# A change to a kernel

A Trainium2 kernel in raw Bass. Each change is traced through the code before it is run; then its result is given, and at the end why.

## The inputs

From the reference program:

~~~python
kernel_name = 'mk_adj_ffn_d1_adj_r2_de0453'
_drawn_inputs = setup_inputs
def setup_inputs(seed: int=0):
    np.random.seed(seed)
    _w = jnp.asarray
    def _rec_inputs():
        import jax
        import jax.numpy as jnp
        _gk = jax.random.key(seed)
        x = -0.000929 + 1 * jax.random.normal(jax.random.fold_in(_gk, 1), (128, 64, 256), jnp.float32)
        _a = jax.random.bernoulli(jax.random.fold_in(_gk, 2), 0.0625, (64, 64))
        adj = _a.astype(jnp.int32)
        return (x, adj)
    x, adj = _rec_inputs()
    def _L0_gnn_setup():
        import jax, jax.numpy as jnp
        import numpy as np
        B, K, DIN, DOUT = (32, 64, 256, 256)
        key = jax.random.key(seed)
        k1, k2, k3, k4 = jax.random.split(key, 4)
        x = jax.random.normal(k1, (B, K, DIN), dtype=jnp.float32)
        adj = jax.random.randint(k2, (K, K), 0, 2, dtype=jnp.int32)
        W = jax.random.normal(k3, (DOUT, 2 * DIN), dtype=jnp.float32) * 0.02
        b = jax.random.normal(k4, (DOUT,), dtype=jnp.float32) * 0.02
        return {'x': x, 'adj': adj, 'W': W, 'b': b}
    _L0_gnn_all = _L0_gnn_setup()
    _L0_gnn_in = {k: v for k, v in _L0_gnn_all.items() if k in ('W', 'b')}
    del _L0_gnn_all
    def _L0_ffn_setup():
        import jax, jax.numpy as jnp
        import numpy as np
        NUM_EXPERTS = 8
        TOP_K = 2
        key = jax.random.key(seed)
        ks = jax.random.split(key, 5)
        B, N, E, H, X = (8, 1024, 256, 384, NUM_EXPERTS)
        s_in = 0.02
        return {'x': jax.random.normal(ks[0], (B, N, E), dtype=jnp.float32), 'Wg': jax.random.normal(ks[1], (E, X), dtype=jnp.float32) * s_in, 'bg': jnp.zeros((X,), dtype=jnp.float32), 'W1': jax.random.normal(ks[2], (X, E, H), dtype=jnp.float32) * (1.0 / np.sqrt(E)), 'b1': jnp.zeros((X, H), dtype=jnp.float32), 'W2': jax.random.normal(ks[3], (X, H, E), dtype=jnp.float32) * (1.0 / np.sqrt(H)), 'b2': jnp.zeros((X, E), dtype=jnp.float32)}
    _L0_ffn_all = _L0_ffn_setup()
    _L0_ffn_in = {k: v for k, v in _L0_ffn_all.items() if k in ('Wg', 'bg', 'W1', 'b1', 'W2', 'b2')}
    del _L0_ffn_all
    return {'x': x, 'adj': adj, 'L0_gnn_W': _L0_gnn_in['W'], 'L0_gnn_b': _L0_gnn_in['b'], 'L0_ffn_Wg': _L0_ffn_in['Wg'], 'L0_ffn_bg': _L0_ffn_in['bg'], 'L0_ffn_W1': _L0_ffn_in['W1'], 'L0_ffn_b1': _L0_ffn_in['b1'], 'L0_ffn_W2': _L0_ffn_in['W2'], 'L0_ffn_b2': _L0_ffn_in['b2']}
def setup_inputs(seed=0):
    import zlib
    import numpy as np
    out = dict(_drawn_inputs(seed))
    spreads = {'L0_ffn_bg': (0.0, 0.1), 'L0_ffn_b1': (0.0, 0.324), 'L0_ffn_b2': (0.0, 0.1)}
    factors = {}
    for name, (base, spread) in spreads.items():
        noise = np.random.default_rng([zlib.crc32(name.encode()), seed]).standard_normal(out[name].shape)
        drawn = base * np.exp(spread * noise) if base else spread * noise
        out[name] = jnp.asarray(drawn.astype(out[name].dtype))
    for name, factor in factors.items():
        out[name] = (out[name] * factor).astype(out[name].dtype)
    return out
~~~

## The kernel

This version passes the check below. Parts that the changes do not touch are left out, as marked.

~~~python
def build(nc, x, adj, adj_t, gnn_wt, gnn_b, wg, bg, w1, b1_t, w2, b2, consts_f, consts_h, out):
    from contextlib import ExitStack
    import concourse.bass as bass
    from concourse import mybir
    F32, F16, BF16 = mybir.dt.float32, mybir.dt.float16, mybir.dt.bfloat16
    I32, U32 = mybir.dt.int32, mybir.dt.uint32
    ALU = mybir.AluOpType
    ACT = mybir.ActivationFunctionType
    AX_X = mybir.AxisListType.X
    ds = bass.ds
    P = 128
    B, NODES, D = x.shape
    TOKENS = B * NODES
    TILES = TOKENS // P
    EXPERTS, _, H = w1.shape
    GROUP = 4
    GROUPS = TILES // GROUP
    DC, HC = D // P, H // P
    EPS = 1e-5
    X_SCALE = 256.0
    W_SCALE = 1024.0
    H_SCALE = 64.0
    OUT_SCALE = H_SCALE * W_SCALE
    BLOCK = 256
    HALVES = BLOCK // P
    LIST_ROWS = TOKENS + BLOCK
    BLOCKS = 2 * TOKENS // BLOCK + EXPERTS
    ZERO_LIST = EXPERTS * LIST_ROWS
    ROWS = ZERO_LIST + BLOCK
    TAIL = 16
    ROW32 = D + TAIL
    ROW16 = 2 * ROW32
    RING = 4 * GROUP
    WCOLS = DC * H
    BRING = 4
    WRING = 4
    WSPARE = 8
    AHEAD = 7
    col = 0
    cols = {}
    for name, n in (("ident", P), ("iota", 2 * GROUP * EXPERTS), ("list_start", GROUP * EXPERTS),
                    ("token", TILES), ("mask", 3), ("mask3", 1), ("block_row", BLOCKS), ("block", BLOCKS),
                    ("whole", EXPERTS * (TOKENS // BLOCK)), ("zero", EXPERTS), ("spare", HALVES), ("landed", BLOCKS),
                    ("euler", GROUP), ("eps", 1)):
        cols[name] = (col, n)
        col += n
    NCF = col
    lists = nc.dram_tensor("lists", [ROWS, ROW32], I32).ap()
    lists16 = lists.bitcast(F16)
    with ExitStack() as ctx:
        def sb(name, shape, dt):
            return ctx.enter_context(nc.sbuf_tensor(name, shape, dt))
        leads = []
        def sem(name, lead=0):
            semaphore = ctx.enter_context(nc.semaphore(name))
            if lead:
                leads.append((semaphore, lead))
            return semaphore
        def lead_of(semaphore):
            return sum(lead for other, lead in leads if other is semaphore)
        bank = [ctx.enter_context(nc.psum_tensor(f"bank{i}", [P, 512], F32)) for i in range(8)]
# ... lines 62 to 67 left out
        X = sb("X", [P, TILES * D], F32)
        cf = sb("cf", [P, NCF], F32)
        ch = sb("ch", [P, 2 * P], F16)
        def const(name):
            a, n = cols[name]
            return cf[:, a:a + n]
# ... lines 74 to 104 left out
        row = sb("row", [P, RING * ROW32], I32)
        row16 = row[:, :].bitcast(F16)
        row_f = row[:, :].bitcast(F32)
# ... lines 108 to 112 left out
        chose2 = sb("chose2", [P, GROUP * 2 * EXPERTS], F32)
        chose = sb("chose", [P, GROUP * EXPERTS], F16)
        chose_g = sb("chose_g", [P, EXPERTS], F32)
        before = sb("before", [P, EXPERTS], F16)
# ... lines 117 to 121 left out
        ge = sb("ge", [P, GROUP], F32)
        gd = sb("gd", [P, GROUP], F32)
        gates = sb("gates", [P, GROUP * 2], F32)
        gate2 = sb("gate2", [P, GROUP * 2 * EXPERTS], F32)
# ... lines 126 to 137 left out
        skip = sb("skip", [P, EXPERTS], F32)
        passed = sb("passed", [P, BLOCKS * EXPERTS], F32)
        skipped = sb("skipped", [P, BLOCKS * EXPERTS], F32)
        owner_f = sb("owner_f", [P, BLOCKS], F32)
        start_f = sb("start_f", [P, 2 * BLOCKS], F32)
        owner = sb("owner", [P, BLOCKS], I32)
        weights_at = sb("weights_at", [P, BLOCKS], I32)
        start = sb("start", [P, BLOCKS], I32)
        list_end = sb("list_end", [P, EXPERTS], I32)
        zeros = sb("zeros", [P, HALVES * ROW32], I32)
        changes = sb("changes", [P, 3 * BLOCKS], F32)
        landed = sb("landed", [P, BLOCKS], I32)
        XCOLS = 2 * DC * BLOCK
        xT = X[:, 0:BRING * XCOLS // 2].bitcast(F16)
        tail = sb("tail", [P, BRING * HALVES * TAIL], I32)
        tail_f = tail[:, :].bitcast(F32)
        HCOLS = 2 * HC * BLOCK
        hf = w_in[:, 0:HCOLS]
        hh = w_in[:, HCOLS:HCOLS + HCOLS // 2].bitcast(F16)
        hl = w_in[:, HCOLS + HCOLS // 2:2 * HCOLS].bitcast(F16)
# ... lines 158 to 165 left out
        s_g0 = sem("s_g0")
        s_gate = sem("s_gate")
        s_tails = sem("s_tails", lead=4)
# ... lines 169 to 203 left out
        s_chose = sem("s_chose", lead=3)
# ... lines 205 to 217 left out
        s_tab = sem("s_tab")
        s_tables = sem("s_tables")
        s_pad = sem("s_pad")
# ... lines 221 to 236 left out
        N_CONST = 6
        def in_loop(s):
            return not isinstance(s, int)
        def has(s, g):
            return in_loop(s) or 0 <= g < GROUPS
        def has_tile(s, t):
            return in_loop(s) or 0 <= t < TILES
        def wait(eng, semaphore, value):
            if not isinstance(value, int) or value > 0:
                eng.wait_ge(semaphore, value + lead_of(semaphore))
        def give_leads(eng, *semaphores):
            for semaphore in semaphores:
                eng.sem_inc(semaphore, lead_of(semaphore))
        def apart(eng, s):
            if in_loop(s):
                eng.sem_inc(s_apart, 1)
        def ring(g):
            return (g % (RING // GROUP)) * GROUP
        block = ctx.enter_context(nc.Block())
        @block.sync
        def _(sp):
            sp.dma_start(X3[:, 0:GROUP, :], x_dram[:, 0:GROUP, :]).then_inc(s_x, 16)
            w1_dram = w1.rearrange("x (c p) h -> p x c h", p=P)
            w2_dram = w2.rearrange("x (c p) h -> p x c h", p=P)
            def w_load(k):
                e, which = k % EXPERTS, k // EXPERTS
                src = (w1_dram, w2_dram)[which][:, e]
                wait(sp, s_wl, k - len(matrix_at) + 1)
                sp.dma_start(matrix_at[k % len(matrix_at)].rearrange("p (c h) -> p c h", h=src.shape[2]),
                             src).then_inc(s_w[k % len(matrix_at)], 16)
            def x_load(g):
                sp.wait_ge(s_x, 16 * g)
                sp.dma_start(X3[:, g * GROUP:(g + 1) * GROUP, :],
                             x_dram[:, g * GROUP:(g + 1) * GROUP, :]).then_inc(s_x, 16)
# ... lines 271 to 275 left out
            def transposes(g):
                wait(sp, s_x1, GROUP * (g + 1))
                sp.dma_start(out_dram[:, ds(g * GROUP, GROUP), :],
                             X3[:, ds(g * GROUP, GROUP), :]).then_inc(s_out, 16)
                for j in range(GROUP):
                    t = g * GROUP + j
                    sp.wait_ge(s_lo2, t + 1)
                    apart(sp, g)
                    wait(sp, s_sp, t - GROUP + 1)
                    apart(sp, g)
                    sp.dma_start_transpose(
                        gT[:, j * 2 * D:(j + 1) * 2 * D].rearrange("p (c t) -> p c t", t=P),
                        row16[:, ds((ring(g) + j) * ROW16, 2 * D)]).then_inc(s_gT[j], 16)
            def load_and_transpose(g):
                sp.wait_ge(s_x, (g + AHEAD) * 16)
                sp.dma_start(X3[:, ds((g + AHEAD) * GROUP, GROUP), :],
                             x_dram[:, ds((g + AHEAD) * GROUP, GROUP), :]).then_inc(s_x, 16)
                transposes(g)
# ... lines 294 to 296 left out
            with sp.Fori(2, GROUPS - AHEAD) as g:
                load_and_transpose(g)
            with sp.Fori(GROUPS - AHEAD, GROUPS) as g:
                transposes(g)
            sp.wait_ge(s_zeros, 2)
            sp.wait_ge(s_tables, 1)
            for e in range(EXPERTS):
                r = sp.value_load(list_end[0:1, e:e + 1], min_val=0, max_val=ROWS - BLOCK)
                sp.dma_start(lists[ds(r, BLOCK), :].rearrange("(p h) c -> p (h c)", h=HALVES),
                             zeros[:, :]).then_inc(s_pad, 16)
            sp.dma_start(lists[ZERO_LIST:ROWS, :].rearrange("(p h) c -> p (h c)", h=HALVES),
                         zeros[:, :]).then_inc(s_pad, 16)
            sp.wait_ge(s_pad, 16 * (EXPERTS + 1))
            sp.wait_ge(s_listed, 1)
            sp.wait_ge(s_tables, 2)
            sp.wait_ge(s_out, 16 * GROUPS)
            def load_rows(n, i):
                b = BRING * n + i
                r = sp.value_load(start[0:1, ds(b, 1)], min_val=0, max_val=ROWS - BLOCK)
                wait(sp, s_hp, HC * (b - BRING + 1))
                sp.dma_start_transpose(
                    xT[:, i * XCOLS:(i + 1) * XCOLS].rearrange("p (c t) -> p c t", t=BLOCK),
                    lists16[ds(r, BLOCK), 0:2 * D]).then_inc(s_xT[i], 16)
            def load_tail(n, i):
                b = BRING * n + i
                r = sp.value_load(start[0:1, ds(b, 1)], min_val=0, max_val=ROWS - BLOCK)
                if in_loop(n):
                    sp.wait_ge(s_part[i % 2], 16 * HALVES * (2 * n - 1 + i // 2))
                sp.dma_start(tail[:, i * HALVES * TAIL:(i + 1) * HALVES * TAIL]
                             .rearrange("p (h c) -> p h c", c=TAIL),
                             lists[ds(r, BLOCK), D:ROW32].rearrange("(h p) c -> p h c", p=P)
                             ).then_inc(s_tail[i], 16)
# ... lines 329 to 341 left out
            for i in range(BRING):
                if i < 2:
                    load_rows(last, i + 2)
                sp.wait_ge(s_part[i % 2], 16 * HALVES * (2 * last - 1 + i // 2))
                load_tail(last, i)
        @block.gpsimd
        def _(pool):
            nc.gpsimd.memset(adjt_i[:, :], 0).then_inc(s_adjz, 1)
            give_leads(pool, s_tails, s_ge)
            pool.wait_ge(s_adjz, 1)
# ... lines 352 to 356 left out
            pool.dma_start(b2s[:, :], b2.rearrange("x e -> (x e)").partition_broadcast(P)).then_inc(s_b12, 16)
            nc.gpsimd.memset(zeros[:, :], 0).then_inc(s_zeros, 1)
            row3 = row[:, :].rearrange("p (t c) -> p t c", c=ROW32)
            nc.gpsimd.memset(row3[:, :, D + 1 + EXPERTS:ROW32], 0)
            pool.wait_ge(s_const, 16 * N_CONST)
            pool.wait_ge(s_zeros, 1)
            nc.gpsimd.tensor_copy(zeros[:, :].rearrange("p (h c) -> p h c", c=ROW32)[:, :, D],
                                  const("spare")).then_inc(s_zeros, 1)
            m = const("mask")
            nc.gpsimd.tensor_copy(bpart[:, 0:D], bb[:, :]).then_inc(s_bias, 1)
            pool.wait_ge(s_bias, 1)
            nc.gpsimd.tensor_tensor(brest[:, 0:D], bb[:, :], bpart[:, 0:D], ALU.subtract).then_inc(s_bias, 1)
            pool.wait_ge(s_bias, 2)
            nc.gpsimd.tensor_copy(bpart[:, D:2 * D], brest[:, 0:D]).then_inc(s_bias, 1)
            pool.wait_ge(s_bias, 3)
            nc.gpsimd.tensor_tensor(brest[:, D:2 * D], brest[:, 0:D], bpart[:, D:2 * D],
                                    ALU.subtract).then_inc(s_bias, 1)
            pool.wait_ge(s_bias, 4)
            nc.gpsimd.tensor_copy(bpart[:, 2 * D:3 * D], brest[:, D:2 * D]).then_inc(s_bias, 1)
            pool.wait_ge(s_bias, 5)
            nc.gpsimd.tensor_scalar(bmask[:, 0:D], bpart[:, 0:D], m[:, 0:1], 1.0, ALU.mult, ALU.mult)
            nc.gpsimd.tensor_scalar(bmask[:, D:2 * D], bpart[:, D:2 * D], m[:, 1:2], 1.0,
                                    ALU.mult, ALU.mult).then_inc(s_bias, 1)
            pool.wait_ge(s_bias, 6)
            nc.gpsimd.tensor_tensor(bmask[:, 0:D], bmask[:, 0:D], bmask[:, D:2 * D], ALU.add).then_inc(s_bias, 1)
            pool.wait_ge(s_bias, 7)
            nc.gpsimd.tensor_scalar(bmask[:, D:2 * D], bpart[:, 2 * D:3 * D], m[:, 2:3], 1.0,
                                    ALU.mult, ALU.mult).then_inc(s_bias, 1)
            pool.wait_ge(s_bias, 8)
            nc.gpsimd.tensor_tensor(bias_rows[:, :], bmask[:, 0:D], bmask[:, D:2 * D], ALU.add).then_inc(s_bias, 1)
            for k in range(2 * EXPERTS):
                e, which = k % EXPERTS, k // EXPERTS
# ... lines 389 to 391 left out
                pool.wait_ge(s_w[k % len(matrix_at)], 16 * (k // len(matrix_at) + 1))
                wait(pool, s_wl, k)
                nc.gpsimd.tensor_scalar(w_sc[:, :], matrix, W_SCALE, 1.0,
                                        ALU.mult, ALU.mult).then_inc(s_wsc, 1)
                pool.wait_ge(s_wsc, k + 1)
                pool.wait_ge(s_wh, k + 1)
                nc.gpsimd.tensor_tensor(lo, w_sc[:, :], hi, ALU.subtract).then_inc(s_wl, 1)
            def exponentials(g):
                wait(pool, s_g0, g)
                pool.wait_ge(s_gap, g + 1)
                nc.gpsimd.tensor_tensor(ge[:, :], const("euler"), gap[:, ds(g * GROUP, GROUP)],
                                        ALU.pow).then_inc(s_ge, 1)
            def tails(g, k):
                n = EXPERTS
                first = k * GROUP * ROW32
                span = slice(first, first + GROUP * ROW32)
                nc.gpsimd.tensor_copy(row[:, span].rearrange("p (t c) -> p t c", c=ROW32)[:, :, D],
                                      cf[:, ds(g * GROUP + cols["token"][0], GROUP)])
                pool.wait_ge(s_g0, g + 1)
                nc.gpsimd.tensor_tensor(gates[:, GROUP:2 * GROUP], gates[:, 0:GROUP], ge[:, :],
                                        ALU.mult).then_inc(s_gate, 1)
                wait(pool, s_chose, g + 1)
                pool.wait_ge(s_gate, 2 * g + 1)
                g4 = gate2[:, :].rearrange("p (t r e) -> p t r e", r=2, e=n)
                nc.gpsimd.tensor_tensor(g4, chose2[:, :].rearrange("p (t r e) -> p t r e", r=2, e=n),
                                        gates[:, :].rearrange("p (r t) -> p t r", r=2).unsqueeze(3)
                                        .to_broadcast([P, GROUP, 2, n]), ALU.mult).then_inc(s_gate, 1)
                pool.wait_ge(s_gate, 2 * g + 2)
                nc.gpsimd.tensor_tensor(
                    row_f[:, span].rearrange("p (t c) -> p t c", c=ROW32)[:, :, D + 1:D + 1 + n],
                    g4[:, :, 0, :], g4[:, :, 1, :], ALU.add).then_inc(s_tails, 1)
            def scatters(g, k, half):
                if half == 0:
                    wait(pool, s_tails, g + 1)
                    apart(pool, g)
                    pool.wait_ge(s_place, g + 1)
                    apart(pool, g)
                for j in range(half * GROUP // 2, (half + 1) * GROUP // 2):
                    slot = k * GROUP + j
                    for r in range(2):
                        pool.indirect_dma_start(
                            out=lists,
                            out_offset=bass.IndirectOffsetOnAxis(
                                ap=place[:, 2 * slot + r:2 * slot + r + 1], axis=0),
                            in_=row[:, slot * ROW32:(slot + 1) * ROW32], in_offset=None,
                        ).then_inc(s_scat[k], 16)
            NR = RING // GROUP
            PER = 16 * 2 * GROUP
            def scattered(n, k):
                pool.wait_ge(s_scat[k], PER * (n + 1))
                pool.sem_inc(s_free, 1)
            def turn(g, k, before_this, last=False):
                scatters(g, k, 0)
                if before_this is not None:
                    scattered(before_this, (k - 1) % NR)
                if not last:
                    exponentials(g + 1)
                scatters(g, k, 1)
                if not last:
                    tails(g + 1, (k + 1) % NR)
            exponentials(0)
            tails(0, 0)
            for k in range(NR):
                turn(k, k, 0 if k else None)
            with pool.Fori(1, GROUPS // NR - 1) as n:
                for k in range(NR):
                    turn(n * NR + k, k, n if k else n - 1)
            n = GROUPS // NR - 1
            for k in range(NR):
                turn(n * NR + k, k, n if k else n - 1, last=k == NR - 1)
            pool.wait_ge(s_scat[NR - 1], PER * (GROUPS // NR))
            pool.sem_inc(s_listed, 1)
            pool.dma_start(out[TOKENS:TOKENS + BLOCK, :].rearrange("(p h) d -> p h d", h=HALVES),
                           zeros[:, :].bitcast(F32).rearrange("p (h c) -> p h c", c=ROW32)[:, :, 0:D]
                           ).then_inc(s_spare, 16)
            pool.wait_ge(s_spare, 16)
            pool.wait_ge(s_out, 16 * GROUPS)
            pool.wait_ge(s_tables, 3)
            def add_results(n, i):
                b, k = BRING * n + i, i % 2
                if in_loop(n):
                    before = pool.value_load(landed[0:1, ds(b, 1)], min_val=1, max_val=16 * HALVES * BLOCKS)
                else:
                    before = 16 * HALVES * ((b + 1) // 2)
                pool.wait_ge(s_tail[i], 16 * (n + 1))
                wait(pool, s_part[1 - k], before)
                apart(pool, n)
                pool.wait_ge(s_y, HALVES * (b + 1))
                apart(pool, n)
                for h in range(HALVES):
                    at = (i * HALVES + h) * TAIL
                    pool.indirect_dma_start(
                        out=out,
                        out_offset=bass.IndirectOffsetOnAxis(ap=tail[:, at:at + 1], axis=0),
                        in_=y[:, (k * HALVES + h) * D:(k * HALVES + h + 1) * D], in_offset=None,
                        compute_op=ALU.add, bounds_check=TOKENS + BLOCK - 1,
                    ).then_inc(s_part[k], 16)
            for i in range(BRING):
                add_results(0, i)
            with pool.Fori(1, BLOCKS // BRING) as n:
                for i in range(BRING):
                    add_results(n, i)
            for k in range(2):
                pool.wait_ge(s_part[k], 16 * HALVES * (BLOCKS // 2))
        @block.scalar
        def _(act):
            act.dma_start(cf[:, :], consts_f).then_inc(s_const, 16)
            act.dma_start(ch[:, :], consts_h).then_inc(s_const, 16)
            act.dma_start(gw[:, :].rearrange("p (c o) -> p c o", o=D),
# ... lines 501 to 505 left out
            def step(s, j):
                tau = GROUP * s + j
                if has_tile(s, tau):
                    k = j
                    src = X[:, ds(tau * D, D)]
                    wait(act, s_nm1, s + 1)
                    wait(act, s_lo1, tau - 3)
                    wait(act, s_nbp, tau - 3)
                    nc.scalar.activation(xf1[:, k * D:(k + 1) * D], src, ACT.Identity,
                                         bias=nm1[:, ds(tau, 1)], scale=rs1[:, ds(tau, 1)])
                    nc.scalar.activation(xn1[:, k * 2 * D:k * 2 * D + D], src, ACT.Identity,
                                         bias=nm1[:, ds(tau, 1)], scale=rs1[:, ds(tau, 1)]).then_inc(s_hi1, 1)
                if has_tile(s, tau - 3):
                    k = (j + 1) % 2
                    act.wait_ge(s_nbp, tau - 2)
                    wait(act, s_gnn, tau - 4)
                    nc.scalar.activation(z[:, k * 2 * D:(k + 1) * 2 * D], ps_nb[k][:, :], ACT.Copy,
                                         scale=1.0 / X_SCALE).then_inc(s_z, 1)
                if has_tile(s, tau - 11):
# ... lines 525 to 527 left out
                    src = X[:, ds(t * D, D)]
                    wait(act, s_nm2, g + 1)
                    wait(act, s_lo2, t - 1)
                    wait(act, s_free, g - RING // GROUP + 1)
                    nc.scalar.activation(xf2[:, k * D:(k + 1) * D], src, ACT.Identity,
                                         bias=nm2[:, ds(t, 1)], scale=rs2[:, ds(t, 1)])
                    nc.scalar.activation(row16[:, ds((ring(g) + jj) * ROW16, D)], src, ACT.Identity,
                                         bias=nm2[:, ds(t, 1)], scale=rs2[:, ds(t, 1)]).then_inc(s_hi2, 1)
                for when, g, mv, sd, mv_ready, sd_ready in ((0, s + 1, mv1, sd1, s_mv1, s_sd1),
                                                            (1, s - 2, mv2, sd2, s_mv2, s_sd2)):
                    if j == when and has(s, g):
                        wait(act, mv_ready, g + 1)
                        nc.scalar.activation(sd[:, :], mv[:, 1:2 * GROUP:2], ACT.Sqrt,
                                             bias=const("eps"), scale=1.0 / X_SCALE ** 2).then_inc(sd_ready, 1)
# ... lines 542 to 553 left out
            def gelus(b, k):
                act.reg_load(experts[k], owner[0:1, ds(b, 1)])
                e = act.snap(experts[k], donate=False, min_val=0, max_val=EXPERTS - 1)
                for c in range(HC):
                    act.wait_ge(s_hp, HC * b + c + 1)
                    wait(act, s_hl, HC * (b - 2) + c + 1)
                    a = (k * HC + c) * BLOCK
                    nc.scalar.activation(hf[:, a:a + BLOCK], ps_h[k][c][:, 0:BLOCK], ACT.Gelu,
                                         bias=b1s[:, ds(e * HC + c, 1)],
                                         scale=1.0 / (X_SCALE * W_SCALE)).then_inc(s_gelu, 1)
            def weigh(n, i):
                b, k = BRING * n + i, i % 2
                e = act.snap(experts[k], donate=False, min_val=0, max_val=EXPERTS - 1)
                act.wait_ge(s_tail[i], 16 * (n + 1))
                wait(act, s_part[k], 16 * HALVES * (2 * n + i // 2))
                act.wait_ge(s_yp, b + 1)
                for h in range(HALVES):
                    nc.scalar.activation(
                        y[:, (k * HALVES + h) * D:(k * HALVES + h + 1) * D], ps_y[k][:, h * D:(h + 1) * D],
                        ACT.Identity, bias=const("zero")[:, 0:1],
                        scale=tail_f[:, ds(e + ((i * HALVES + h) * TAIL + 1), 1)]).then_inc(s_y0, 1)
# ... lines 575 to 657 left out
            def owner_weights(b, k):
                pe.reg_load(w_at[k], weights_at[0:1, ds(b, 1)])
            def base(k):
                return pe.snap(w_at[k], donate=False, min_val=0, max_val=(EXPERTS - 1) * WCOLS)
# ... lines 662 to 703 left out
        def _(dve):
# ... lines 705 to 707 left out
            def set_up():
# ... lines 709 to 716 left out
                NW = DC * EXPERTS
# ... lines 718 to 724 left out
                v.tensor_scalar(deg_rows[:, :], ps_place[:, 0:P], const("mask3"), None, ALU.mult).then_inc(s_deg, 1)
            def cut_weights(k):
                e, which = k % EXPERTS, k // EXPERTS
                dve.wait_ge(s_w[k % len(matrix_at)], 16 * (k // len(matrix_at) + 1))
                v.tensor_scalar((w1h, w2h)[which][:, e * WCOLS:(e + 1) * WCOLS], matrix_at[k % len(matrix_at)],
                                W_SCALE, None, ALU.mult).then_inc(s_wh, 1)
            def inverse(g, sd, rs, sd_ready, rs_ready, now):
                dve.wait_ge(sd_ready, now)
                v.reciprocal(rs[:, ds(g * GROUP, GROUP)], sd[:, :]).then_inc(rs_ready, 1)
            def shifts(g, mv, rs, nm, rs_ready, nm_ready, now):
                dve.wait_ge(rs_ready, now)
                v.scalar_tensor_tensor(
                    out=nm[:, ds(g * GROUP, GROUP)], in0=mv[:, 0:2 * GROUP:2], scalar=-1.0,
                    in1=rs[:, ds(g * GROUP, GROUP)], op0=ALU.mult, op1=ALU.mult).then_inc(nm_ready, 1)
            def aggregate(g, stat, mv, bn_ready, bn_now, mv_ready, nm_ready, now):
                if in_loop(now) or now > 0:
                    dve.wait_ge(nm_ready, now)
                dve.wait_ge(bn_ready, bn_now)
                apart(dve, g)
                for i in range(GROUP):
                    last = v.bn_aggr(mv[:, 2 * i:2 * i + 2], stat[:, 6 * i:6 * i + 6])
                last.then_inc(mv_ready, 1)
            def step(s, j, ahead):
# ... lines 748 to 776 left out
                if has_tile(s, tau - 5):
                    k = (j + 1) % 2
                    xt = X[:, ds((tau - 5) * D, D)]
                    dve.wait_ge(s_gnn, now)
                    v.tensor_tensor(xt, ps_gnn[k][:, 0:D], xt, ALU.add).then_inc(s_x1, 1)
                if j == 0 and has(s, s - 5):
                    best_gates(slot)
# ... lines 784 to 791 left out
                if has_tile(s, tau + 8):
# ... lines 793 to 795 left out
                    if jj == 0:
                        wait(dve, s_mv1, ahead)
                        apart(dve, s)
                    v.bn_stats(stat1[:, jj * 6:jj * 6 + 6], X[:, ds((tau + 8) * D, D)]).then_inc(s_bn1, 1)
# ... lines 800 to 817 left out
                    shifts(s - 2, mv2, rs2, nm2, s_rs2, s_nm2, slot)
                if has_tile(s, tau - 12):
                    g, k = s - 3, j % 2
                    a = (ring(g) + j) * ROW16
                    dve.wait_ge(s_hi2, now)
                    v.tensor_tensor(row16[:, ds(a + D, D)], xf2[:, k * D:(k + 1) * D],
                                    row16[:, ds(a, D)], ALU.subtract).then_inc(s_lo2, 1)
                if choosing:
                    either(s - 4, slot)
                if j == 3 and has(s, s + 2):
                    aggregate(s + 2, stat1, mv1, s_bn1, GROUP * (s + 3), s_mv1, s_nm1, ahead)
                if j == 0 and has(s, s - 2):
                    aggregate(s - 2, stat2, mv2, s_bn2, now, s_mv2, s_nm2, slot)
            n = EXPERTS
            def best_scores(g, slot):
                dve.wait_ge(s_score, slot)
                apart(dve, g)
                for i in range(GROUP):
                    last = v.max(best[:, 8 * i:8 * i + 8], score[:, n * i:n * (i + 1)])
                last.then_inc(s_best, 1)
            def best_indices(g, slot):
                dve.wait_ge(s_best, slot)
                apart(dve, g)
                for i in range(GROUP):
                    last = v.max_index(best_i[:, 8 * i:8 * i + 8], best[:, 8 * i:8 * i + 8],
                                       score[:, n * i:n * (i + 1)])
                last.then_inc(s_best_i, 1)
            def indices_as_floats(g, slot):
                b3 = best[:, :].rearrange("p (t k) -> p t k", k=8)
                v.tensor_tensor(gap[:, ds(g * GROUP, GROUP)], b3[:, :, 1], b3[:, :, 0],
                                ALU.subtract).then_inc(s_gap, 1)
                dve.wait_ge(s_best_i, slot)
                v.tensor_copy(best_f[:, :].rearrange("p (t r) -> p t r", r=2),
                              best_i[:, :].rearrange("p (t k) -> p t k", k=8)[:, :, 0:2]).then_inc(s_best_f, 1)
            def one_hot(g, slot):
                dve.wait_ge(s_best_f, slot)
                dve.wait_ge(s_tails, slot)
                v.tensor_tensor(chose2[:, :].rearrange("p (q e) -> p q e", e=n),
                                const("iota").rearrange("p (q e) -> p q e", e=n),
                                best_f[:, :].unsqueeze(2).to_broadcast([P, 2 * GROUP, n]),
                                ALU.is_equal).then_inc(s_chose2, 1)
            def either(g, slot):
                dve.wait_ge(s_chose2, slot)
                c4 = chose2[:, :].rearrange("p (t r e) -> p t r e", r=2, e=n)
                v.tensor_tensor(chose[:, :].rearrange("p (t e) -> p t e", e=n),
                                c4[:, :, 0, :], c4[:, :, 1, :], ALU.add).then_inc(s_chose, 1)
            def group_counts(g, slot):
                dve.wait_ge(s_chose, slot)
                v.tensor_reduce(chose_g[:, :], chose[:, :].rearrange("p (t e) -> p e t", e=n),
                                AX_X, ALU.add).then_inc(s_chose_g, 1)
            def gate_divisors(slot):
                dve.wait_ge(s_ge, slot)
                v.tensor_scalar(gd[:, :], ge[:, :], 1.0, OUT_SCALE, ALU.add, ALU.mult).then_inc(s_gd, 1)
            def best_gates(slot):
                dve.wait_ge(s_gd, slot)
                v.reciprocal(gates[:, 0:GROUP], gd[:, :]).then_inc(s_g0, 1)
            def expert_places(slot):
                dve.wait_ge(s_pp, slot)
                v.tensor_tensor(place_e[:, :], ps_place[:, 0:GROUP * n], const("list_start"),
                                ALU.add).then_inc(s_place_e, 1)
            def add_counts(slot):
                dve.wait_ge(s_chose_g, slot)
                v.tensor_tensor(before[:, :], before[:, :], chose_g[:, :], ALU.add)
            def chosen_places(slot):
                dve.wait_ge(s_place_e, slot)
                v.tensor_tensor(place2[:, :].rearrange("p (t r e) -> p t r e", r=2, e=n),
                                chose2[:, :].rearrange("p (t r e) -> p t r e", r=2, e=n),
                                place_e[:, :].rearrange("p (t e) -> p t e", e=n).unsqueeze(2)
                                .to_broadcast([P, GROUP, 2, n]), ALU.mult).then_inc(s_place2, 1)
            def sum_places(slot):
                dve.wait_ge(s_place2, slot)
                v.tensor_reduce(place_f[:, :], place2[:, :].rearrange("p (q e) -> p q e", e=n), AX_X,
                                ALU.add).then_inc(s_place_f, 1)
            def write_places(g, slot):
                dve.wait_ge(s_place_f, slot)
                v.tensor_copy(place[:, ds(2 * ring(g), 2 * GROUP)], place_f[:, :]).then_inc(s_place, 1)
# ... lines 894 to 909 left out
            dve.wait_ge(s_b12, 32)
            v.tensor_scalar(b2s[:, :], b2s[:, :], OUT_SCALE, None, ALU.mult).then_inc(s_b2, 1)
            dve.wait_ge(s_b2, 1)
            most = TOKENS // BLOCK
            dve.wait_ge(s_cntp, 1)
            v.tensor_copy(count[:, :], ps_place[:, 0:n]).then_inc(s_tab, 1)
            dve.wait_ge(s_tab, 1)
            v.tensor_tensor(list_end[:, :], count[:, :], const("list_start")[:, 0:n], ALU.add).then_inc(s_tables, 1)
            v.tensor_tensor(full[:, :].rearrange("p (e k) -> p e k", k=most),
                            count[:, :].unsqueeze(2).to_broadcast([P, n, most]),
                            const("whole").rearrange("p (e k) -> p e k", k=most), ALU.is_gt).then_inc(s_tab, 1)
            dve.wait_ge(s_tab, 2)
            v.tensor_reduce(nblk[:, :], full[:, :].rearrange("p (e k) -> p e k", k=most), AX_X,
                            ALU.add).then_inc(s_tab, 1)
            dve.wait_ge(s_tab, 3)
            v.tensor_tensor_scan(cum[:, :], nblk[:, :], const("zero"), 0.0, ALU.add, ALU.add).then_inc(s_tab, 1)
            v.tensor_scalar(skip[:, :], nblk[:, :], -float(BLOCK), float(LIST_ROWS), ALU.mult,
                            ALU.add).then_inc(s_tab, 1)
            dve.wait_ge(s_tab, 5)
            p3 = passed[:, :].rearrange("p (b e) -> p b e", e=n)
            v.tensor_tensor(p3, cum[:, :].unsqueeze(1).to_broadcast([P, BLOCKS, n]),
                            const("block").unsqueeze(2).to_broadcast([P, BLOCKS, n]),
                            ALU.is_le).then_inc(s_tab, 1)
            dve.wait_ge(s_tab, 6)
            v.tensor_tensor(skipped[:, :].rearrange("p (b e) -> p b e", e=n), p3,
                            skip[:, :].unsqueeze(1).to_broadcast([P, BLOCKS, n]), ALU.mult).then_inc(s_tab, 1)
            v.tensor_reduce(owner_f[:, :], p3, AX_X, ALU.add).then_inc(s_tab, 1)
            dve.wait_ge(s_tab, 7)
            v.tensor_reduce(start_f[:, 0:BLOCKS], skipped[:, :].rearrange("p (b e) -> p b e", e=n), AX_X,
                            ALU.add).then_inc(s_tab, 1)
            dve.wait_ge(s_tab, 8)
            v.tensor_scalar(owner[:, :], owner_f[:, :], float(EXPERTS - 1), None, ALU.min).then_inc(s_tab, 1)
            dve.wait_ge(s_tab, 10)
            v.tensor_scalar(weights_at[:, :], owner[:, :], float(WCOLS), None, ALU.mult).then_inc(s_tab, 1)
            v.tensor_tensor(start_f[:, BLOCKS:2 * BLOCKS], start_f[:, 0:BLOCKS], const("block_row"),
                            ALU.add).then_inc(s_tab, 1)
            dve.wait_ge(s_tab, 12)
            v.tensor_scalar(start[:, :], start_f[:, BLOCKS:2 * BLOCKS], float(ZERO_LIST), None,
                            ALU.min).then_inc(s_tables, 1)
            c0, c1, c2 = (changes[:, i * BLOCKS:(i + 1) * BLOCKS] for i in range(3))
            v.memset(c0[:, 0:1], 1.0)
            v.tensor_tensor(c0[:, 1:BLOCKS], owner_f[:, 1:BLOCKS], owner_f[:, 0:BLOCKS - 1], ALU.subtract)
            v.tensor_scalar(c1, owner_f[:, :], float(EXPERTS), None, ALU.is_ge).then_inc(s_tab, 1)
            dve.wait_ge(s_tab, 13)
            v.tensor_tensor(c2, c0, c1, ALU.max).then_inc(s_tab, 1)
            dve.wait_ge(s_tab, 14)
            v.tensor_scalar(c0, c2, 1.0, 16.0 * HALVES, ALU.min, ALU.mult).then_inc(s_tab, 1)
            dve.wait_ge(s_tab, 15)
            v.tensor_tensor(landed[:, :], c0, const("landed"), ALU.add).then_inc(s_tables, 1)
            experts = {}
            def cut(b, k):
                if not (isinstance(b, int) and b == 0):
                    experts[1 - k] = dve.value_load(owner[0:1, ds(b - 1, 1)], min_val=0, max_val=EXPERTS - 1)
                for c in range(HC):
                    a = (k * HC + c) * BLOCK
                    dve.wait_ge(s_gelu, HC * b + c + 1)
                    wait(dve, s_yp, b - 1)
                    v.tensor_scalar(hh[:, a:a + BLOCK], hf[:, a:a + BLOCK], H_SCALE, None,
                                    ALU.mult).then_inc(s_hh, 1)
                    dve.wait_ge(s_hh, HC * b + c + 1)
                    v.scalar_tensor_tensor(out=hl[:, a:a + BLOCK], in0=hf[:, a:a + BLOCK],
                                           scalar=H_SCALE, in1=hh[:, a:a + BLOCK],
                                           op0=ALU.mult, op1=ALU.subtract).then_inc(s_hl, 1)
            def results(n, i):
                b, k = BRING * n + i, i % 2
                e = experts[k]
                for h in range(HALVES):
                    yh = y[:, (k * HALVES + h) * D:(k * HALVES + h + 1) * D]
                    dve.wait_ge(s_y0, HALVES * b + h + 1)
                    v.scalar_tensor_tensor(
                        out=yh, in0=b2s[:, ds(e * D, D)], scalar=tail_f[:, ds(e + ((i * HALVES + h) * TAIL + 1), 1)],
                        in1=yh, op0=ALU.mult, op1=ALU.add).then_inc(s_y, 1)
            dve.wait_ge(s_tables, 2)
            cut(0, 0)
            for i in range(1, BRING):
# ... lines 985 to 992 left out
def host_constants(tokens, experts, group, block):
# ... lines 994 to 996 left out
    blocks = 2 * tokens // block + experts
    list_rows = tokens + block
    def rows(a):
        return np.broadcast_to(np.asarray(a, np.float32).reshape(1, -1), (p, np.size(a)))
    parts = [
        np.eye(p, dtype=np.float32),
        rows(np.tile(np.arange(experts), 2 * group)),
        rows(np.tile(np.arange(experts) * list_rows, group)),
        (np.arange(tiles)[None, :] * p + np.arange(p)[:, None]).astype(np.float32),
        (np.arange(p)[:, None] == np.arange(3)[None, :]).astype(np.float32),
        (np.arange(p)[:, None] < 3).astype(np.float32),
        rows(np.arange(blocks) * block),
        rows(np.arange(blocks)),
        rows(np.tile(np.arange(tokens // block) * block, experts)),
        rows(np.zeros(experts)),
        (tokens + np.arange(p)[:, None] * (block // p) + np.arange(block // p)[None, :]).astype(np.float32),
        rows(16 * (block // p) * ((np.arange(blocks) - 1) // 2)),
        rows(np.e * np.ones(group)),
        np.full((p, 1), 1e-5 / 256.0 ** 2, np.float32),
    ]
    below = (np.arange(p)[:, None] < np.arange(p)[None, :]).astype(np.float16)
    return (np.ascontiguousarray(np.concatenate(parts, 1)),
            np.ascontiguousarray(np.concatenate([below, np.ones((p, p), np.float16)], 1)))
def kernel(x, adj, L0_gnn_W, L0_gnn_b, L0_ffn_Wg, L0_ffn_bg, L0_ffn_W1, L0_ffn_b1, L0_ffn_W2, L0_ffn_b2):
    import concourse.bacc as bacc
    import numpy as np
# ... lines 1023 to 1026 left out
    experts, _, h = w1.shape
# ... lines 1028 to 1033 left out
        "b1_t": b1.reshape(experts, h // 128, 128).transpose(2, 0, 1).reshape(128, -1),
        "w2": np.asarray(L0_ffn_W2), "b2": np.asarray(L0_ffn_b2),
        "consts_f": consts_f, "consts_h": consts_h,
    }
    arrays = {k: np.ascontiguousarray(a) for k, a in arrays.items()}
    nc = bacc.Bacc("TRN2", target_bir_lowering=False, num_devices=1)
    args = {k: nc.dram_tensor(f"in_{k}", a.shape, mybir.dt.from_np(a.dtype), kind="ExternalInput").ap()
            for k, a in arrays.items()}
    tokens = x.shape[0] * x.shape[1]
    out = nc.dram_tensor("out_x", [tokens + 256, x.shape[2]], mybir.dt.float32, kind="ExternalOutput").ap()
    build(nc, **args, out=out)
    result = run_bass_kernel_spmd(nc, [{f"in_{k}": a for k, a in arrays.items()}], core_ids=[0])
    return result.results[0]["out_x"][:tokens].reshape(x.shape)
~~~

## The check

Each version is built for the chip and then run in the instruction-level simulator with its race detector on. The run must end, and the outputs must be finite and agree with the reference within bounds. A version can fail by a data race, a semaphore race, a deadlock, NaN or inf, wrong values, a read of memory that it has not written, or a refusal by the build. The simulator fills memory that was never written with NaN and refuses most reads of bytes that still belong to an earlier tile.

## Change 1, to the kernel above

~~~diff
--- before.py
+++ after.py
@@ -26,7 +26,7 @@
     LIST_ROWS = TOKENS + BLOCK
     BLOCKS = 2 * TOKENS // BLOCK + EXPERTS
     ZERO_LIST = EXPERTS * LIST_ROWS
-    ROWS = ZERO_LIST + BLOCK
+    ROWS = ZERO_LIST + 2 * BLOCK
     TAIL = 16
     ROW32 = D + TAIL
     ROW16 = 2 * ROW32
@@ -35,12 +35,13 @@
     BRING = 4
     WRING = 4
     WSPARE = 8
+    LATE = 13
     AHEAD = 7
     col = 0
     cols = {}
     for name, n in (("ident", P), ("iota", 2 * GROUP * EXPERTS), ("list_start", GROUP * EXPERTS),
-                    ("token", TILES), ("mask", 3), ("mask3", 1), ("block_row", BLOCKS), ("block", BLOCKS),
-                    ("whole", EXPERTS * (TOKENS // BLOCK)), ("zero", EXPERTS), ("spare", HALVES), ("landed", BLOCKS),
+                    ("token", TILES), ("mask", 3), ("mask3", 1), ("block_row", BLOCKS), ("block", BLOCKS), ("zeros_at", BLOCKS),
+                    ("whole", EXPERTS * (TOKENS // BLOCK)), ("zero", EXPERTS), ("spare", 2 * HALVES), ("landed", BLOCKS),
                     ("euler", GROUP), ("eps", 1)):
         cols[name] = (col, n)
         col += n
@@ -144,8 +145,9 @@
         weights_at = sb("weights_at", [P, BLOCKS], I32)
         start = sb("start", [P, BLOCKS], I32)
         list_end = sb("list_end", [P, EXPERTS], I32)
-        zeros = sb("zeros", [P, HALVES * ROW32], I32)
-        changes = sb("changes", [P, 3 * BLOCKS], F32)
+        zeros = sb("zeros", [P, 2 * HALVES * ROW32], I32)
+        past = sb("past", [P, BLOCKS], F32)
+        changes = sb("changes", [P, 2 * BLOCKS], F32)
         landed = sb("landed", [P, BLOCKS], I32)
         XCOLS = 2 * DC * BLOCK
         xT = X[:, 0:BRING * XCOLS // 2].bitcast(F16)
@@ -252,6 +254,25 @@
                 eng.sem_inc(s_apart, 1)
         def ring(g):
             return (g % (RING // GROUP)) * GROUP
+        def tails(eng, ops, g, k):
+            n = EXPERTS
+            first = k * GROUP * ROW32
+            span = slice(first, first + GROUP * ROW32)
+            ops.tensor_copy(row[:, span].rearrange("p (t c) -> p t c", c=ROW32)[:, :, D],
+                                  cf[:, ds(g * GROUP + cols["token"][0], GROUP)])
+            eng.wait_ge(s_g0, g + 1)
+            ops.tensor_tensor(gates[:, GROUP:2 * GROUP], gates[:, 0:GROUP], ge[:, :],
+                                    ALU.mult).then_inc(s_gate, 1)
+            wait(eng, s_chose, g + 1)
+            eng.wait_ge(s_gate, 2 * g + 1)
+            g4 = gate2[:, :].rearrange("p (t r e) -> p t r e", r=2, e=n)
+            ops.tensor_tensor(g4, chose2[:, :].rearrange("p (t r e) -> p t r e", r=2, e=n),
+                                    gates[:, :].rearrange("p (r t) -> p t r", r=2).unsqueeze(3)
+                                    .to_broadcast([P, GROUP, 2, n]), ALU.mult).then_inc(s_gate, 1)
+            eng.wait_ge(s_gate, 2 * g + 2)
+            ops.tensor_tensor(
+                row_f[:, span].rearrange("p (t c) -> p t c", c=ROW32)[:, :, D + 1:D + 1 + n],
+                g4[:, :, 0, :], g4[:, :, 1, :], ALU.add).then_inc(s_tails, 1)
         block = ctx.enter_context(nc.Block())
         @block.sync
         def _(sp):
@@ -303,10 +324,12 @@
             for e in range(EXPERTS):
                 r = sp.value_load(list_end[0:1, e:e + 1], min_val=0, max_val=ROWS - BLOCK)
                 sp.dma_start(lists[ds(r, BLOCK), :].rearrange("(p h) c -> p (h c)", h=HALVES),
-                             zeros[:, :]).then_inc(s_pad, 16)
-            sp.dma_start(lists[ZERO_LIST:ROWS, :].rearrange("(p h) c -> p (h c)", h=HALVES),
-                         zeros[:, :]).then_inc(s_pad, 16)
-            sp.wait_ge(s_pad, 16 * (EXPERTS + 1))
+                             zeros[:, 0:HALVES * ROW32]).then_inc(s_pad, 16)
+            sp.dma_start(lists[ZERO_LIST:ZERO_LIST + BLOCK, :].rearrange("(p h) c -> p (h c)", h=HALVES),
+                         zeros[:, 0:HALVES * ROW32]).then_inc(s_pad, 16)
+            sp.dma_start(lists[ZERO_LIST + BLOCK:ROWS, :].rearrange("(p h) c -> p (h c)", h=HALVES),
+                         zeros[:, HALVES * ROW32:2 * HALVES * ROW32]).then_inc(s_pad, 16)
+            sp.wait_ge(s_pad, 16 * (EXPERTS + 2))
             sp.wait_ge(s_listed, 1)
             sp.wait_ge(s_tables, 2)
             sp.wait_ge(s_out, 16 * GROUPS)
@@ -398,28 +421,11 @@
                 nc.gpsimd.tensor_tensor(lo, w_sc[:, :], hi, ALU.subtract).then_inc(s_wl, 1)
             def exponentials(g):
                 wait(pool, s_g0, g)
+                if not in_loop(g) and g > LATE:
+                    wait(pool, s_tails, g)
                 pool.wait_ge(s_gap, g + 1)
                 nc.gpsimd.tensor_tensor(ge[:, :], const("euler"), gap[:, ds(g * GROUP, GROUP)],
                                         ALU.pow).then_inc(s_ge, 1)
-            def tails(g, k):
-                n = EXPERTS
-                first = k * GROUP * ROW32
-                span = slice(first, first + GROUP * ROW32)
-                nc.gpsimd.tensor_copy(row[:, span].rearrange("p (t c) -> p t c", c=ROW32)[:, :, D],
-                                      cf[:, ds(g * GROUP + cols["token"][0], GROUP)])
-                pool.wait_ge(s_g0, g + 1)
-                nc.gpsimd.tensor_tensor(gates[:, GROUP:2 * GROUP], gates[:, 0:GROUP], ge[:, :],
-                                        ALU.mult).then_inc(s_gate, 1)
-                wait(pool, s_chose, g + 1)
-                pool.wait_ge(s_gate, 2 * g + 1)
-                g4 = gate2[:, :].rearrange("p (t r e) -> p t r e", r=2, e=n)
-                nc.gpsimd.tensor_tensor(g4, chose2[:, :].rearrange("p (t r e) -> p t r e", r=2, e=n),
-                                        gates[:, :].rearrange("p (r t) -> p t r", r=2).unsqueeze(3)
-                                        .to_broadcast([P, GROUP, 2, n]), ALU.mult).then_inc(s_gate, 1)
-                pool.wait_ge(s_gate, 2 * g + 2)
-                nc.gpsimd.tensor_tensor(
-                    row_f[:, span].rearrange("p (t c) -> p t c", c=ROW32)[:, :, D + 1:D + 1 + n],
-                    g4[:, :, 0, :], g4[:, :, 1, :], ALU.add).then_inc(s_tails, 1)
             def scatters(g, k, half):
                 if half == 0:
                     wait(pool, s_tails, g + 1)
@@ -447,10 +453,10 @@
                 if not last:
                     exponentials(g + 1)
                 scatters(g, k, 1)
-                if not last:
-                    tails(g + 1, (k + 1) % NR)
+                if not last and (in_loop(g) or g + 1 < LATE):
+                    tails(pool, nc.gpsimd, g + 1, (k + 1) % NR)
             exponentials(0)
-            tails(0, 0)
+            tails(pool, nc.gpsimd, 0, 0)
             for k in range(NR):
                 turn(k, k, 0 if k else None)
             with pool.Fori(1, GROUPS // NR - 1) as n:
@@ -461,7 +467,7 @@
                 turn(n * NR + k, k, n if k else n - 1, last=k == NR - 1)
             pool.wait_ge(s_scat[NR - 1], PER * (GROUPS // NR))
             pool.sem_inc(s_listed, 1)
-            pool.dma_start(out[TOKENS:TOKENS + BLOCK, :].rearrange("(p h) d -> p h d", h=HALVES),
+            pool.dma_start(out[TOKENS:TOKENS + 2 * BLOCK, :].rearrange("(p h) d -> p h d", h=2 * HALVES),
                            zeros[:, :].bitcast(F32).rearrange("p (h c) -> p h c", c=ROW32)[:, :, 0:D]
                            ).then_inc(s_spare, 16)
             pool.wait_ge(s_spare, 16)
@@ -484,7 +490,7 @@
                         out=out,
                         out_offset=bass.IndirectOffsetOnAxis(ap=tail[:, at:at + 1], axis=0),
                         in_=y[:, (k * HALVES + h) * D:(k * HALVES + h + 1) * D], in_offset=None,
-                        compute_op=ALU.add, bounds_check=TOKENS + BLOCK - 1,
+                        compute_op=ALU.add, bounds_check=TOKENS + 2 * BLOCK - 1,
                     ).then_inc(s_part[k], 16)
             for i in range(BRING):
                 add_results(0, i)
@@ -824,6 +830,8 @@
                                     row16[:, ds(a, D)], ALU.subtract).then_inc(s_lo2, 1)
                 if choosing:
                     either(s - 4, slot)
+                if j == 0 and not in_loop(s) and LATE <= s - 5 < GROUPS:
+                    tails(dve, v, s - 5, (s - 5) % (RING // GROUP))
                 if j == 3 and has(s, s + 2):
                     aggregate(s + 2, stat1, mv1, s_bn1, GROUP * (s + 3), s_mv1, s_nm1, ahead)
                 if j == 0 and has(s, s - 2):
@@ -941,21 +949,23 @@
             v.tensor_scalar(owner[:, :], owner_f[:, :], float(EXPERTS - 1), None, ALU.min).then_inc(s_tab, 1)
             dve.wait_ge(s_tab, 10)
             v.tensor_scalar(weights_at[:, :], owner[:, :], float(WCOLS), None, ALU.mult).then_inc(s_tab, 1)
+            v.tensor_scalar(past[:, :], owner_f[:, :], float(EXPERTS), 2.0 * BLOCK, ALU.is_ge, ALU.mult)
             v.tensor_tensor(start_f[:, BLOCKS:2 * BLOCKS], start_f[:, 0:BLOCKS], const("block_row"),
                             ALU.add).then_inc(s_tab, 1)
             dve.wait_ge(s_tab, 12)
-            v.tensor_scalar(start[:, :], start_f[:, BLOCKS:2 * BLOCKS], float(ZERO_LIST), None,
+            v.tensor_tensor(start_f[:, 0:BLOCKS], start_f[:, BLOCKS:2 * BLOCKS], past[:, :],
+                            ALU.add).then_inc(s_tab, 1)
+            dve.wait_ge(s_tab, 13)
+            v.tensor_tensor(start[:, :], start_f[:, 0:BLOCKS], const("zeros_at"),
                             ALU.min).then_inc(s_tables, 1)
-            c0, c1, c2 = (changes[:, i * BLOCKS:(i + 1) * BLOCKS] for i in range(3))
+            c0, c1 = (changes[:, i * BLOCKS:(i + 1) * BLOCKS] for i in range(2))
             v.memset(c0[:, 0:1], 1.0)
-            v.tensor_tensor(c0[:, 1:BLOCKS], owner_f[:, 1:BLOCKS], owner_f[:, 0:BLOCKS - 1], ALU.subtract)
-            v.tensor_scalar(c1, owner_f[:, :], float(EXPERTS), None, ALU.is_ge).then_inc(s_tab, 1)
-            dve.wait_ge(s_tab, 13)
-            v.tensor_tensor(c2, c0, c1, ALU.max).then_inc(s_tab, 1)
+            v.tensor_tensor(c0[:, 1:BLOCKS], owner_f[:, 1:BLOCKS], owner_f[:, 0:BLOCKS - 1],
+                            ALU.subtract).then_inc(s_tab, 1)
             dve.wait_ge(s_tab, 14)
-            v.tensor_scalar(c0, c2, 1.0, 16.0 * HALVES, ALU.min, ALU.mult).then_inc(s_tab, 1)
+            v.tensor_scalar(c1, c0, 1.0, 16.0 * HALVES, ALU.min, ALU.mult).then_inc(s_tab, 1)
             dve.wait_ge(s_tab, 15)
-            v.tensor_tensor(landed[:, :], c0, const("landed"), ALU.add).then_inc(s_tables, 1)
+            v.tensor_tensor(landed[:, :], c1, const("landed"), ALU.add).then_inc(s_tables, 1)
             experts = {}
             def cut(b, k):
                 if not (isinstance(b, int) and b == 0):
@@ -1007,9 +1017,11 @@
         (np.arange(p)[:, None] < 3).astype(np.float32),
         rows(np.arange(blocks) * block),
         rows(np.arange(blocks)),
+        rows(experts * list_rows + np.arange(blocks) % 2 * block),
         rows(np.tile(np.arange(tokens // block) * block, experts)),
         rows(np.zeros(experts)),
         (tokens + np.arange(p)[:, None] * (block // p) + np.arange(block // p)[None, :]).astype(np.float32),
+        (tokens + block + np.arange(p)[:, None] * (block // p) + np.arange(block // p)[None, :]).astype(np.float32),
         rows(16 * (block // p) * ((np.arange(blocks) - 1) // 2)),
         rows(np.e * np.ones(group)),
         np.full((p, 1), 1e-5 / 256.0 ** 2, np.float32),
@@ -1040,7 +1052,7 @@
     args = {k: nc.dram_tensor(f"in_{k}", a.shape, mybir.dt.from_np(a.dtype), kind="ExternalInput").ap()
             for k, a in arrays.items()}
     tokens = x.shape[0] * x.shape[1]
-    out = nc.dram_tensor("out_x", [tokens + 256, x.shape[2]], mybir.dt.float32, kind="ExternalOutput").ap()
+    out = nc.dram_tensor("out_x", [tokens + 2 * 256, x.shape[2]], mybir.dt.float32, kind="ExternalOutput").ap()
     build(nc, **args, out=out)
     result = run_bass_kernel_spmd(nc, [{f"in_{k}": a for k, a in arrays.items()}], core_ids=[0])
     return result.results[0]["out_x"][:tokens].reshape(x.shape)
~~~

### Trace

1. Hunks in order.
 - `ROWS` becomes `ZERO_LIST + 2 * BLOCK`; `LATE = 13` is new.
 - `cols` gains `zeros_at` (BLOCKS columns); `spare` grows to `2 * HALVES`.
 - SBUF: `zeros` doubles, `past` is new, `changes` loses a third.
 - `tails` becomes shared, with `eng` and `ops`.
 - SP issues two zero-list pads; `s_pad` wait is 16 * (EXPERTS + 2).
 - Pool `exponentials` waits on `s_tails` for static g > 13; Pool skips tails from group 13.
 - Spare rows of `out` go from 256 to 512, in the clear, `bounds_check` and allocation.
 - DVE `step` runs `tails` at j == 0.
 - DVE tables: `past`, a new `start`, a shorter `landed`, renumbered `s_tab`.
 - Host rows are added.

2. Sizes. TOKENS = 8192, GROUPS = 16, BLOCKS = 64 + 8 = 72, LIST_ROWS = 8448, ZERO_LIST = 67584, ROWS = 68096, ROW32 = 272, NR = 4. SBUF growth per partition: `zeros` 2176 B, `cf` 288 + 8 B, `past` +288, `changes` -288, about 2.4 KiB. The total cannot be formed because allocations are left out.

3. Host order against `cols`: block, zeros_at, whole, zero, spare (two arrays of 2 columns), landed, euler, eps. The host list has the same order. `np.arange(blocks) % 2 * block` gives 0 or 256, so `zeros_at` is 67584 or 67840. The sequence agrees.

4. Zero lists. `zeros` viewed as four rows of 272 takes `const("spare")` [P, 4] in column D. Pad one writes ZERO_LIST + 2p + h with token 8192 + 2p + h; pad two writes the next 256 rows with 8448 + 2p + h. Expert pads use `zeros[:, 0:HALVES * ROW32]`, shape [128, 544], matching. There are 8 + 2 = 10 pads and the wait is 160. The `max_val=ROWS - BLOCK` bound is 67840, the largest `start`. The `out` clear is [128, 4, 256] on both sides, and the largest token is 8703 = the bound. All in range, and the list pads are written before SP's loads.

5. `s_tab` by hand: count 1, full 2, nblk 3, cum 4, skip 5, p3 6, skipped 7, owner_f 8, start_f 9, owner 10, weights_at 11, sum with `block_row` 12, sum with `past` 13, c0 difference 14, c1 15. Waits 12, 13, 14 and 15 each cover the operand read next. `past` has no increment: is it complete at wait 12? It precedes the increment-12 instruction on VectorE, which the Trainium skill's TensorE page calls strict FIFO; its VectorE page warns that a directly following reader can be stale, but here an intervening instruction and a completion wait separate them. The new write to `start_f[:, 0:BLOCKS]` follows wait 12, met only when the reader of that half is done. `s_tables` still reaches 1, 2, 3.

6. Values of `start`. With N real blocks, a surplus block b has start_f + block_row = 67584 + 256 * (b - N); adding 512 makes at least 68096, so the minimum is `zeros_at`. A real block starts below 7 * 8448 + 8192 = 67328, so the minimum keeps it. Floats are exact here.

7. Does the shorter `landed` let two accumulates meet on one row? If the owner changes, c1 = 32 and `landed` is 32 * ((b + 1) // 2), which includes b - 1. Otherwise the wait stops at b - 3. Block b - 2 has landed through `weigh`'s wait on `s_part[k]`, then `s_y0`, `s_y`, and Pool's `s_y` wait. So only b - 1 may overlap. Same expert: distinct tokens, and only its final block has padding. Both surplus: opposite parity, so spare rows 8192..8447 against 8448..8703. First surplus after a partial block: the owner changes, and it waits. An owner jump over an empty expert is clipped by `ALU.min` at 1. No overlap remains.

8. Groups done by each engine. Static turns 0..3 do tails 1..4; loop turns 4..11 do 5..12; turn 12 tests 13 < 13 and skips. DVE does 13, 14, 15 at s = 18, 19, 20. In a loop `has(s, s + 2)` is always true, so loop trips cannot exceed s = 13; s = 18..20 are therefore static, as `not in_loop(s)` requires. Every group has one producer.

9. Semaphores across the hand-over. Pool's 13 tails leave `s_gate` = 26 and `s_tails` = 13 plus lead 4. DVE's tails(13) waits `s_gate` 27 after its own increment, then 28. Could Pool increments still be arriving? `one_hot` waits `s_tails`; the lead of 4 and `s_chose`'s lead of 3 fit slot = s, so `one_hot(13)` needs tails(12), whose final instruction follows Pool's wait for 26. DVE's increments are ordered after Pool's.

10. WAR on `row`. tails(13) writes ring slot 1, last scattered by group 9. Pool's `scattered` wait precedes `s_free`; ACT's write of group 13 waits `s_free` >= 10; DVE waits `s_hi2` for that group's `lo2` subtraction at s = 16. Thus DVE at s = 18 is behind group 9's scatter. Columns D..D+8 are disjoint from the transposes' first D words. Groups 14 and 15 follow identically.

11. `ge`: tails(13) reads it on DVE. Pool's exponentials(14) waits `s_tails` for 14, and exponentials(15) for 15; exponentials(13) follows tails(12) on Pool. scatters(13, 0) already waits for `s_tails` 14, so the added wait cannot newly block Pool. `gates` and `gate2` were released by the same `s_tails` chain, and `best_gates` precedes tails in the step. The final row write raises `s_tails`, which Pool's scatter waits on.

12. Can DVE block itself? tails(s - 5) needs `s_g0` = s - 4, from `best_gates` printed earlier at j == 0, and `s_chose` = s - 4, from either(s - 5). The danger is `one_hot(s - 4)` or `gate_divisors(s - 4)` issued between `best_gates` and tails at j == 0: the first would wait for a tails later on its own queue. Those placements and `choosing` are left out. Group s - 4's final `lo2` is written at j = 3 of step s - 1, and its transposes and scores come later, which points to choosing after j == 0, though this does not prove it.

13. Operands: F32 to I32 copy of tokens, F32 products with a broadcast [P, 4, 2, 8], all SBUF at partition 0. `chosen_places` has the same form on DVE, so the engine change is legal. Removing the Pool tails removes its `s_g0`, `s_chose` and `s_gate` waits, but scatters(g) still waits on `s_tails` and `s_place`.

14. Forecast: a pass. The riskiest new access is DVE's write of the ring tails, closed by the `s_free` to `s_hi2` chain, with `ge` closed by the added `s_tails` wait. The residual risk is a DVE self-wait in unprinted step lines, then SBUF space.

Verdict before the run: it passes the check (chance of passing: 83 in 100).

### Result

The version passed the check.

## Why change 1 passed

A near version failed with a data race:

~~~text
RaceCondition: Single-core race (core 0)
READ(out_x) without proper synchronization with prior op WRITE(out_x) that updates s_part1 to 1072, but this READ only waited on s_part1 >= 1056. Both are SDMA packets (numbered per (queue, engine) ring, over the whole run, in the order their producers registered them): prior is packet #269 on SWDGE queue 0 (qPoolDynamic) engine 0; current is packet #271 on SWDGE queue 0 (qPoolDynamic) engine 0: same ring (engine 0), but no packet from #269 up to (not including) #271 carries DMB, and a bit on the later packet itself orders nothing before it. Remedy: DMB on the earlier packet (or one between th [cut]
[cut]
~~~

From that version to this one:

~~~diff
--- before.py
+++ after.py
@@ -147,4 +147,5 @@
         list_end = sb("list_end", [P, EXPERTS], I32)
         zeros = sb("zeros", [P, 2 * HALVES * ROW32], I32)
+        past = sb("past", [P, BLOCKS], F32)
         changes = sb("changes", [P, 2 * BLOCKS], F32)
         landed = sb("landed", [P, BLOCKS], I32)
@@ -949,8 +950,12 @@
             dve.wait_ge(s_tab, 10)
             v.tensor_scalar(weights_at[:, :], owner[:, :], float(WCOLS), None, ALU.mult).then_inc(s_tab, 1)
+            v.tensor_scalar(past[:, :], owner_f[:, :], float(EXPERTS), 2.0 * BLOCK, ALU.is_ge, ALU.mult)
             v.tensor_tensor(start_f[:, BLOCKS:2 * BLOCKS], start_f[:, 0:BLOCKS], const("block_row"),
                             ALU.add).then_inc(s_tab, 1)
             dve.wait_ge(s_tab, 12)
-            v.tensor_tensor(start[:, :], start_f[:, BLOCKS:2 * BLOCKS], const("zeros_at"),
+            v.tensor_tensor(start_f[:, 0:BLOCKS], start_f[:, BLOCKS:2 * BLOCKS], past[:, :],
+                            ALU.add).then_inc(s_tab, 1)
+            dve.wait_ge(s_tab, 13)
+            v.tensor_tensor(start[:, :], start_f[:, 0:BLOCKS], const("zeros_at"),
                             ALU.min).then_inc(s_tables, 1)
             c0, c1 = (changes[:, i * BLOCKS:(i + 1) * BLOCKS] for i in range(2))
@@ -958,7 +963,7 @@
             v.tensor_tensor(c0[:, 1:BLOCKS], owner_f[:, 1:BLOCKS], owner_f[:, 0:BLOCKS - 1],
                             ALU.subtract).then_inc(s_tab, 1)
-            dve.wait_ge(s_tab, 13)
+            dve.wait_ge(s_tab, 14)
             v.tensor_scalar(c1, c0, 1.0, 16.0 * HALVES, ALU.min, ALU.mult).then_inc(s_tab, 1)
-            dve.wait_ge(s_tab, 14)
+            dve.wait_ge(s_tab, 15)
             v.tensor_tensor(landed[:, :], c1, const("landed"), ALU.add).then_inc(s_tables, 1)
             experts = {}
~~~

The easiest place to break was two surplus blocks accumulating onto the same spare rows of `out`. The change drops the `c1` flag that gave every surplus block 32 in `landed`, so a surplus block that follows another no longer waits for it. Only alternating zero lists can keep the two apart.

In the near version `start` was the minimum of the raw sum and `zeros_at`. With N real blocks, surplus block b has sum 67584 + 256 * (b - N). For odd N, block N takes min(67584, 67840) = 67584 and block N + 1 takes min(67840, 67584) = 67584: one list, the same spare tokens.

The message fits, although it names no block. The wait 1056 = 32 * 33 on `s_part1` belongs to block 68 without an owner change. Block 67's two scatters raise `s_part1` to 1072 and 1088. So N was likely 67.

`past` adds 512 to surplus sums, making each at least 68096, above 67840, so the minimum always returns `zeros_at`, and parity separates the lists.

The deciding rule, from the message and the Trainium skill's DMA page alike, is that an accumulate touching bytes of an earlier one must be ordered after its completion, in this kernel by a wait for its semaphore. With disjoint rows none is needed. The near version on a chip: not run.

The trace in hindsight. Steps 6 and 7 decided it: the added 512 lifts every surplus sum to at least 68096, and opposite parity then gives spare rows 8192..8447 against 8448..8703. That is the near version's fault, closed by the line that closes it, though step 14 ranks the ring tails as riskier. Step 12 rested on left-out lines, the definition of `choosing` and the placement of `one_hot` and `gate_divisors`; the pass shows that DVE does not block itself. Step 2 left the SBUF total open; the build accepted it.

To carry over. When a wait between accumulating DMAs is replaced by alternating destinations, compute the clamped address of the first two surplus blocks for both parities of the real block count; a minimum against an alternating limit can return the unclamped sum and make the two coincide.
